# Macaron block: FP4 feed-forward, causal attention, second FP4 feed-forward

A Trainium2 kernel in Tile, and a series of changes to it. Each change is traced through the code, then its result is given.

The 4 x 2048 rows are handled as 32 pairs of 128-row tiles, and a Python-unrolled loop staggers the stages of different pairs: `f1_step` runs the first feed-forward ahead, then attention and the second feed-forward follow for older pairs. Each pair's rows stay in one `xt` tile from `load` to the store in `down2`, with twelve slots for that tag. TensorE multiplies fp16 high and low parts into the PSUM tiles `pu`, `ps` and `po`; VectorE and ScalarE quantise, apply the maximum-shifted softmax and evacuate; GpSimd does the layer-norm root; the SP queue issues the loads, stores and DMA transposes. Tile derives the waits from data accesses and from tile slots, and keeps the first-write order within a tag, and manual edges order Silu against Exp on ScalarE.

## The reference

~~~python
import numpy as np
import jax
import jax.numpy as jnp
def _softmax(x, axis=-1):
    return jax.nn.softmax(x, axis=axis)
def _gelu(x):
    return jax.nn.gelu(x, approximate=True)
def _silu(x):
    return jax.nn.silu(x)
def _sigmoid(x):
    return jax.nn.sigmoid(x)
def _layernorm(x, axis=-1, eps=1e-05):
    m = jnp.mean(x, axis=axis, keepdims=True)
    v = jnp.var(x, axis=axis, keepdims=True)
    return (x - m) / jnp.sqrt(v + eps)
def _scatter_add(tgt, idx, src, axis=0):
    return tgt.at[idx].add(src)
def _segment_sum(src, seg, n):
    return jax.ops.segment_sum(src, seg, n)
kernel_name = 'mk_macaron_d1_jaxref_r4_75b678'
def setup_inputs(seed: int=0):
    np.random.seed(seed)
    _w = jnp.asarray
    def _L0_attn_setup():
        import jax, jax.numpy as jnp
        import numpy as np
        D_MODEL = 256
        D_K = 256
        B = 4
        T = 512
        key = jax.random.key(seed)
        k_x, k_q, k_k, k_v = jax.random.split(key, 4)
        s = 1.0 / np.sqrt(D_MODEL)
        return {'x': jax.random.normal(k_x, (B, T, D_MODEL), dtype=jnp.float32), 'Wq': jax.random.normal(k_q, (D_MODEL, D_K), dtype=jnp.float32) * s, 'Wk': jax.random.normal(k_k, (D_MODEL, D_K), dtype=jnp.float32) * s, 'Wv': jax.random.normal(k_v, (D_MODEL, D_K), dtype=jnp.float32) * s}
    _L0_attn_in = _L0_attn_setup()
    def _L0_ffn_setup():
        import jax, jax.numpy as jnp
        import numpy as np
        BLOCK = 16
        _GRID = jnp.array([0.0, 0.5, 1.0, 1.5, 2.0, 3.0, 4.0, 6.0], dtype=jnp.float32)
        _MID = jnp.array([0.25, 0.75, 1.25, 1.75, 2.5, 3.5, 5.0], dtype=jnp.float32)
        def fp4_quant_dequant(x):
            shape = x.shape
            xb = x.reshape(shape[:-1] + (shape[-1] // BLOCK, BLOCK))
            scale = jnp.max(jnp.abs(xb), axis=-1, keepdims=True) / 6.0
            scale = jnp.maximum(scale, jnp.float32(1e-12))
            xn = xb / scale
            idx = jnp.searchsorted(_MID, jnp.abs(xn))
            q = _GRID[idx] * jnp.sign(xn) * scale
            return q.reshape(shape)
        def fp4_linear(x, w):
            xq = fp4_quant_dequant(x)
            wq = fp4_quant_dequant(w)
            return jnp.einsum('bsk,nk->bsn', xq, wq)
        key = jax.random.key(seed)
        k1, k2, k3, k4 = jax.random.split(key, 4)
        H, I = (256, 704)
        x = jax.random.normal(k1, (4, 1024, H), dtype=jnp.float32)
        w_gate = jax.random.normal(k2, (I, H), dtype=jnp.float32) * 0.02
        w_up = jax.random.normal(k3, (I, H), dtype=jnp.float32) * 0.02
        w_down = jax.random.normal(k4, (H, I), dtype=jnp.float32) * 0.02
        return {'x': x, 'w_gate': w_gate, 'w_up': w_up, 'w_down': w_down}
    _L0_ffn_in = _L0_ffn_setup()
    _d = {'L0_attn_x': _L0_attn_in['x'], 'L0_attn_Wq': _L0_attn_in['Wq'], 'L0_attn_Wk': _L0_attn_in['Wk'], 'L0_attn_Wv': _L0_attn_in['Wv'], 'L0_ffn_w_gate': _L0_ffn_in['w_gate'], 'L0_ffn_w_up': _L0_ffn_in['w_up'], 'L0_ffn_w_down': _L0_ffn_in['w_down']}
    _x0 = _d['L0_attn_x']
    _d['L0_attn_x'] = jax.random.normal(jax.random.fold_in(jax.random.key(seed), 1), (4, 2048, 256), dtype=_x0.dtype)
    del _x0
    return _d
def reference(L0_attn_x, L0_attn_Wq, L0_attn_Wk, L0_attn_Wv, L0_ffn_w_gate, L0_ffn_w_up, L0_ffn_w_down):
    def _L0_attn_ref(x, Wq, Wk, Wv):
        import jax, jax.numpy as jnp
        import numpy as np
        D_MODEL = 256
        D_K = 256
        B = 4
        T = 512
        Q = jnp.einsum('btd,dk->btk', x, Wq)
        K = jnp.einsum('btd,dk->btk', x, Wk)
        V = jnp.einsum('btd,dk->btk', x, Wv)
        scale = 1.0 / jnp.sqrt(jnp.asarray(D_K, dtype=x.dtype))
        scores = jnp.einsum('bqk,bsk->bqs', Q, K) * scale
        t = scores.shape[1]
        causal = jnp.triu(jnp.ones((t, t), dtype=bool), k=1)
        scores = jnp.where(causal[None, :, :], jnp.asarray(-jnp.inf, dtype=scores.dtype), scores)
        weights = jax.nn.softmax(scores, axis=-1)
        return jnp.einsum('bqs,bsk->bqk', weights, V)
    def _L0_ffn_ref(x, w_gate, w_up, w_down):
        import jax, jax.numpy as jnp
        import numpy as np
        BLOCK = 16
        _GRID = jnp.array([0.0, 0.5, 1.0, 1.5, 2.0, 3.0, 4.0, 6.0], dtype=jnp.float32)
        _MID = jnp.array([0.25, 0.75, 1.25, 1.75, 2.5, 3.5, 5.0], dtype=jnp.float32)
        def fp4_quant_dequant(x):
            shape = x.shape
            xb = x.reshape(shape[:-1] + (shape[-1] // BLOCK, BLOCK))
            scale = jnp.max(jnp.abs(xb), axis=-1, keepdims=True) / 6.0
            scale = jnp.maximum(scale, jnp.float32(1e-12))
            xn = xb / scale
            idx = jnp.searchsorted(_MID, jnp.abs(xn))
            q = _GRID[idx] * jnp.sign(xn) * scale
            return q.reshape(shape)
        def fp4_linear(x, w):
            xq = fp4_quant_dequant(x)
            wq = fp4_quant_dequant(w)
            return jnp.einsum('bsk,nk->bsn', xq, wq)
        gate = fp4_linear(x, w_gate)
        y = fp4_linear(x, w_up)
        h = jax.nn.silu(gate) * y
        return fp4_linear(h, w_down)
    x = L0_attn_x
    x = x + 0.5 * _L0_ffn_ref(_layernorm(x, axis=-1), L0_ffn_w_gate, L0_ffn_w_up, L0_ffn_w_down)
    x = x + _L0_attn_ref(_layernorm(x, axis=-1), L0_attn_Wq, L0_attn_Wk, L0_attn_Wv)
    x = x + 0.5 * _L0_ffn_ref(_layernorm(x, axis=-1), L0_ffn_w_gate, L0_ffn_w_up, L0_ffn_w_down)
    return x
_drawn_inputs = setup_inputs
def setup_inputs(seed=0):
    import zlib
    import numpy as np
    out = dict(_drawn_inputs(seed))
    spreads = {}
    factors = {}
    for name, (base, spread) in spreads.items():
        noise = np.random.default_rng([zlib.crc32(name.encode()), seed]).standard_normal(out[name].shape)
        drawn = base * np.exp(spread * noise) if base else spread * noise
        out[name] = jnp.asarray(drawn.astype(out[name].dtype))
    for name, factor in factors.items():
        out[name] = (out[name] * factor).astype(out[name].dtype)
    return out
~~~

## The kernel

This version passes the check below.

~~~python
from contextlib import ExitStack
import concourse.bass as bass
import concourse.tile as tile
from concourse import bass_isa, mybir
from concourse._compat import with_exitstack
F32 = mybir.dt.float32
F16 = mybir.dt.float16
BF16 = mybir.dt.bfloat16
I32 = mybir.dt.int32
U16 = mybir.dt.uint16
AF = mybir.ActivationFunctionType
ALU = mybir.AluOpType
AX = mybir.AxisListType
PSUM = bass.MemoryType.PSUM
P = 128
D = 256
DF = 704
BLK = 16
XB = D // BLK
HB = DF // BLK
UH = DF // 2
G = 512
TPG = G // P
PPG = G // (2 * P)
NKD = 17
PB = 8
FILL = 1
SLACK = 2
DOWN = 2.0**-14
NUDGE = 1.0 + 3.0 * 2.0**-10
ROUND = 1.5 * 2.0**32
UPB = 1.0 + 2.0**-22
FIX = 1.0 - 2.0**-21
C6 = UPB / 6.0
CLAMP = 1e-12 * UPB
EXPO = 0x7F800000
LN2 = 0.6931471805599453
def upper(ap):
    return ap.bitcast(BF16).rearrange("p (n two) -> p n two", two=2)[:, :, 1]
@with_exitstack
def macaron(ctx: ExitStack, tc: tile.TileContext, x, wqT, wkT, wv, wgu, wdn, out):
    nc = tc.nc
    V, S, T, GP, SY = nc.vector, nc.scalar, nc.tensor, nc.gpsimd, nc.sync
    B, N, _ = x.shape
    NG = N // G
    NPR = N // (2 * P)
    const = ctx.enter_context(tc.tile_pool(name="const", bufs=1))
    wguT = const.tile([P, 2, 2, 2 * DF], F16, name="wguT")
    wdT = const.tile([P, 2, NKD, P], F16, name="wdT")
    a16 = const.tile([P, 2, 2, D], F16, name="a16")
    wv16 = const.tile([P, 2, 2, D], F16, name="wv16")
    mask = const.tile([P, P], F32, name="mask")
    mhalf = const.tile([P, 2], F32, name="mhalf")
    GP.memset(mhalf, -0.5)
    GP.memset(mask, 0.0)
    GP.affine_select(
        out=mask, in_=mask, pattern=[[-1, P]], compare_op=ALU.is_ge, fill=-3.0e38,
        base=0, channel_multiplier=1,
    )
    MX_G, MX_U, MX_D, MX_V, MX_A = range(5)
    mx = const.tile([P, 5], F32, name="mx")
    ma = const.tile([P, 5], F32, name="ma")
    eb = const.tile([P, 5], F32, name="eb")
    cw = const.tile([P, 5], F32, name="cw")
    cgu = const.tile([P, 2], F32, name="cgu")
    icu = const.tile([P, 1], F32, name="icu")
    kd = const.tile([P, 1], F32, name="kd")
    ksc = const.tile([P, 2], F32, name="ksc")
    kv = const.tile([P, 1], F32, name="kv")
    def quads(lo, hi):
        while lo < hi:
            c, p0 = divmod(lo, P)
            p1 = min(p0 + {0: 128, 32: 32, 64: 64, 96: 32}[p0], p0 + hi - lo)
            yield c, p0, p1
            lo += p1 - p0
    xp = ctx.enter_context(tc.tile_pool(name="xp", bufs=2))
    fx = ctx.enter_context(tc.tile_pool(name="fx", bufs=2))
    fh = ctx.enter_context(tc.tile_pool(name="fh", bufs=2))
    sm = ctx.enter_context(tc.tile_pool(name="sm", bufs=4))
    ps_gu = ctx.enter_context(tc.tile_pool(name="ps_gu", bufs=2, space=PSUM))
    ps_sc = ctx.enter_context(tc.tile_pool(name="ps_sc", bufs=2, space=PSUM))
    ps_o = ctx.enter_context(tc.tile_pool(name="ps_o", bufs=2, space=PSUM))
    wstack = ExitStack()
    wp = wstack.enter_context(tc.tile_pool(name="wprep", bufs=1))
    gu = wp.tile([P, 11, D], F32, name="gu")
    dn = wp.tile([P, 2, DF], F32, name="dn")
    qt = wp.tile([P, 2, D], F32, name="qt")
    kt = wp.tile([P, 2, D], F32, name="kt")
    vt = wp.tile([P, 2, D], F32, name="vt")
    gbm = wp.tile([P, 11, XB], F32, name="gbm")
    dbm = wp.tile([P, 2, HB], F32, name="dbm")
    gparts = [slice(0, 3), slice(3, 6), slice(6, 9), slice(9, 11)]
    own = const.tile([P, 2, 11], F32, name="own")
    GP.memset(own, 0.0)
    for r0 in range(0, 2 * DF, UH):
        for c, p0, p1 in quads(r0, r0 + UH):
            GP.memset(own[p0:p1, (r0 // UH) % 2, c : c + 1], 1.0)
    def load_gu():
        for c in gparts:
            SY.dma_start(gu[:, c, :], wgu.rearrange("(c p) d -> p c d", p=P)[:, c, :])
    def load_rest():
        SY.dma_start(dn, wdn.rearrange("(c p) d -> p c d", p=P))
        for t, w in ((qt, wqT), (kt, wkT), (vt, wv)):
            SY.dma_start(t, w.rearrange("(c p) d -> p c d", p=P))
    def norms(k, floor):
        GP.partition_all_reduce(ma[:, k], mx[:, k], P, bass_isa.ReduceOp.max)
        V.tensor_scalar(ma[:, k], ma[:, k], floor, None, ALU.max)
        V.tensor_scalar(eb[:, k].bitcast(I32), ma[:, k].bitcast(I32), EXPO, None, ALU.bitwise_and)
        V.tensor_scalar(cw[:, k].bitcast(I32), eb[:, k].bitcast(I32), EXPO, None, ALU.bitwise_xor)
    def block_max(bm, w, nb):
        V.tensor_reduce(
            bm, w.rearrange("p r (k b) -> p r b k", b=nb), AX.X, ALU.max, apply_absolute_value=True
        )
    def quantise(w, bm, rsc, nr, nb, parts, dst, done):
        sx = wp.tile([P, nr, nb], F32, name=f"wsx{nb}")
        inv = wp.tile([P, nr, nb], F32, name=f"winv{nb}")
        f = wp.tile([P, nr, nb * BLK], F16, name=f"wf{nb}")
        V.tensor_scalar(sx, bm, C6, CLAMP, ALU.mult, ALU.max)
        for r in parts:
            V.reciprocal(inv[:, r, :], sx[:, r, :])
            n = r.stop - r.start
            rk = lambda ap: ap[:, r, :].rearrange("p r (k b) -> p r k b", b=nb)
            flat = lambda ap: ap[:, r, :].rearrange("p r n -> p (r n)")
            bc = lambda ap: ap[:, r, None, :].to_broadcast([P, n, BLK, nb])
            V.tensor_tensor(rk(w), rk(w), bc(inv), ALU.mult)
            S.activation(flat(f), upper(flat(w)), AF.Copy, scale=DOWN * NUDGE)
            fr = flat(f).bitcast(U16)
            V.tensor_scalar(fr, fr, ROUND, ROUND, ALU.add, ALU.subtract)
        V.tensor_tensor(sx, sx, rsc, ALU.mult)
        V.tensor_scalar(sx, sx, 2.0**24, None, ALU.mult)
        for r in parts:
            n = r.stop - r.start
            rk = lambda ap: ap[:, r, :].rearrange("p r (k b) -> p r k b", b=nb)
            bc = lambda ap: ap[:, r, None, :].to_broadcast([P, n, BLK, nb])
            V.tensor_tensor(rk(w), rk(f), bc(sx), ALU.mult)
            S.copy(dst[:, r, 0, :], w[:, r, :])
            ins = V.tensor_tensor(dst[:, r, 1, :], w[:, r, :], dst[:, r, 0, :], ALU.subtract)
            done(r)
        return ins
    def prepare_gu():
        rmx = wp.tile([P, 2, 11], F32, name="rmx")
        for c in gparts:
            block_max(gbm[:, c, :], gu[:, c, :], XB)
        V.tensor_reduce(rmx[:, 1, :], gbm, AX.X, ALU.max)
        V.tensor_tensor(rmx[:, 0, :], rmx[:, 1, :], own[:, 0, :], ALU.mult)
        V.tensor_tensor(rmx[:, 1, :], rmx[:, 1, :], own[:, 1, :], ALU.mult)
        V.tensor_reduce(mx[:, 0:2], rmx, AX.X, ALU.max)
        norms(slice(MX_G, MX_U + 1), 6.0 * CLAMP)
        V.tensor_scalar(cgu, eb[:, 0:2], 2.0**-20 * FIX, None, ALU.mult)
        V.reciprocal(icu, cgu[:, 1:2])
        V.tensor_scalar(icu, icu, CLAMP, None, ALU.mult)
        rsc = wp.tile([P, 11], F32, name="rsc")
        V.tensor_scalar(rsc, own[:, 1, :], cw[:, 1:2], None, ALU.mult)
        V.scalar_tensor_tensor(rsc, own[:, 0, :], cw[:, 0:1], rsc, ALU.mult, ALU.add)
        gn = wp.tile([P, 11, 2, D], F16, name="gn")
        def done(r):
            for c in range(r.start, r.stop):
                SY.dma_start_transpose(
                    wguT[:, :, :, c * P : (c + 1) * P].rearrange("p a b t -> p (a b) t"),
                    gn[:, c, :, :].rearrange("p a d -> p (a d)"),
                )
        return quantise(gu, gbm, rsc[:, :, None].to_broadcast([P, 11, XB]), 11, XB, gparts, gn, done)
    def prepare_dn():
        block_max(dbm, dn, HB)
        V.tensor_reduce(mx[:, MX_D : MX_D + 1], dbm, AX.XY, ALU.max)
        norms(slice(MX_D, MX_D + 1), 6.0 * CLAMP)
        V.tensor_tensor(kd, cgu[:, 1:2], eb[:, MX_D : MX_D + 1], ALU.mult)
        V.tensor_scalar(kd, kd, 2.0**-21 * FIX, None, ALU.mult)
        dq = wp.tile([P, 2, 2, DF], F16, name="dq")
        tail = DF - 5 * P
        def done(r):
            m = r.start
            de = wp.tile([P, 2, P], F16, name="de", bufs=2)
            for a in range(2):
                S.copy(de[:, a, :tail], dq[:, m, a, 5 * P :])
                S.copy(de[:, a, tail:], dq[:, m, a, : P - tail])
            SY.dma_start_transpose(wdT[:, m, 0:5, :], dq[:, m, 0, : 5 * P])
            SY.dma_start_transpose(wdT[:, m, 5:10, :], dq[:, m, 1, : 5 * P])
            SY.dma_start_transpose(wdT[:, m, 10:12, :], de.rearrange("p a t -> p (a t)"))
            SY.dma_start_transpose(wdT[:, m, 12:17, :], dq[:, m, 0, P - tail :])
        rsc = cw[:, MX_D : MX_D + 1, None].to_broadcast([P, 2, HB])
        quantise(dn, dbm, rsc, 2, HB, [slice(0, 1), slice(1, 2)], dq, done)
    def prepare_attn():
        at = wp.tile([P, 2, D], F32, name="at")
        for m in range(2):
            pa = ps_o.tile([P, 512], F32, name="po")
            for c in range(2):
                T.matmul(pa[:, :D], qt[:, c, m * P : (m + 1) * P], kt[:, c, :], start=c == 0, stop=c == 1)
            S.copy(at[:, m, :], pa[:, :D])
        V.tensor_reduce(mx[:, MX_V : MX_V + 1], vt, AX.XY, ALU.max, apply_absolute_value=True)
        V.tensor_reduce(mx[:, MX_A : MX_A + 1], at, AX.XY, ALU.max, apply_absolute_value=True)
        norms(slice(MX_V, MX_A + 1), 1e-30)
        V.tensor_scalar(ksc[:, 0:1], eb[:, MX_A : MX_A + 1], 2.0**-21, None, ALU.mult)
        V.tensor_scalar(ksc[:, 1:2], eb[:, MX_A : MX_A + 1], -(2.0**-21), None, ALU.mult)
        V.tensor_scalar(kv, eb[:, MX_V : MX_V + 1], 2.0**-6, None, ALU.mult)
        c13 = wp.tile([P, 2], F32, name="c13")
        V.tensor_scalar(c13, cw[:, MX_V : MX_A + 1], 2.0**12, None, ALU.mult)
        for w16, w, k in ((wv16, vt, 0), (a16, at, 1)):
            S.activation(w16[:, 0, :, :], w, AF.Copy, scale=c13[:, k : k + 1])
            V.scalar_tensor_tensor(w16[:, 1, :, :], w, c13[:, k : k + 1], w16[:, 0, :, :], ALU.mult, ALU.subtract)
    def layernorm(xt, sums, pre):
        nm = sm.tile([P, 2], F32, name=f"{pre}nm")
        sq = sm.tile([P, 2], F32, name=f"{pre}sq")
        xc = fx.tile([P, 2, D], F32, name="xc", bufs=4)
        junk = fx.tile([P, D], BF16, name=f"{pre}junk", bufs=1)
        S.activation(nm, sums, AF.Copy, scale=-1.0 / D)
        for j in range(2):
            S.activation(xc[:, j, :], xt[:, j, :], AF.Identity, bias=nm[:, j : j + 1])
            S.activation(junk, xc[:, j, :], AF.Square, accum_out=sq[:, j : j + 1])
        ve = sm.tile([P, 2], F32, name=f"{pre}ve")
        rs = sm.tile([P, 2], F32, name=f"{pre}rs")
        r2 = sm.tile([P, 2], F32, name=f"{pre}r2")
        GP.tensor_scalar(ve, sq, 1.0 / D, 1e-5, ALU.mult, ALU.add)
        GP.tensor_tensor(rs, ve, mhalf, ALU.pow)
        GP.tensor_tensor(r2, rs, rs, ALU.mult)
        GP.tensor_tensor(r2, r2, ve, ALU.mult)
        GP.tensor_scalar(r2, r2, -0.5, 1.5, ALU.mult, ALU.add)
        GP.tensor_tensor(rs, rs, r2, ALU.mult)
        return xc, rs
    def ffn_x(xc, rs):
        bm = sm.tile([P, 2, XB], F32, name="xbm")
        V.tensor_reduce(
            bm, xc.rearrange("p j (k b) -> p j b k", b=XB), AX.X, ALU.max, apply_absolute_value=True
        )
        sx = sm.tile([P, 2, XB], F32, name="xs")
        inv = sm.tile([P, 2, XB], F32, name="xinv")
        sh = sm.tile([P, 2, XB], BF16, name="xsh")
        sl = sm.tile([P, 2, XB], F16, name="xsl")
        rb = rs[:, :, None].to_broadcast([P, 2, XB])
        V.tensor_tensor(sx, bm, rb, ALU.mult)
        V.tensor_scalar(sx, sx, C6, CLAMP, ALU.mult, ALU.max)
        V.reciprocal(inv, sx)
        V.tensor_tensor(inv, inv, rb, ALU.mult)
        S.activation(sh, sx, AF.Copy, scale=2.0**23)
        V.scalar_tensor_tensor(sl, sx, 2.0**23, sh, ALU.mult, ALU.subtract)
        xk = xc.rearrange("p j (k b) -> p j k b", b=XB)
        V.tensor_tensor(xk, xk, inv[:, :, None, :].to_broadcast([P, 2, BLK, XB]), ALU.mult)
        f = fx.tile([P, 2, D], F16, name="xf")
        fl = f.rearrange("p j d -> p (j d)")
        S.activation(fl, upper(xc.rearrange("p j d -> p (j d)")), AF.Copy, scale=DOWN * NUDGE)
        V.tensor_scalar(fl.bitcast(U16), fl.bitcast(U16), ROUND, ROUND, ALU.add, ALU.subtract)
        q = fx.tile([P, 2, 2, BLK, XB], F16, name="xq", bufs=1)
        gk = f.rearrange("p j (k b) -> p j k b", b=XB)
        for a, sc in ((0, sh), (1, sl)):
            V.tensor_tensor(q[:, :, a], gk, sc[:, :, None, :].to_broadcast([P, 2, BLK, XB]), ALU.mult)
        qT = fx.tile([P, 8, P], F16, name="xqT")
        SY.dma_start_transpose(qT, q.rearrange("p j h k b -> p (j h k b)"))
        return qT
    def ffn_gu(qT):
        h = fh.tile([P, 2, DF], F32, name="h")
        for j in range(2):
            for u in range(2):
                pu = ps_gu.tile([P, 2, 512], F32, name="pu")
                for s in range(2):
                    c0 = (2 * u + s) * UH
                    for c in range(2):
                        for a in range(2):
                            T.matmul(
                                pu[:, s, :UH], qT[:, 4 * j + c, :], wguT[:, a, c, c0 : c0 + UH],
                                start=c == 0 and a == 0, stop=False,
                            )
                    for c in range(2):
                        T.matmul(
                            pu[:, s, :UH], qT[:, 4 * j + 2 + c, :], wguT[:, 0, c, c0 : c0 + UH],
                            start=False, stop=c == 1,
                        )
                sg = fh.tile([P, UH], F32, name="sg")
                silu(S.activation(sg, pu[:, 0, :UH], AF.Silu, scale=cgu[:, 0:1]))
                V.tensor_tensor(h[:, j, u * UH : (u + 1) * UH], sg, pu[:, 1, :UH], ALU.mult)
        return h
    def ffn_h(h):
        bm = sm.tile([P, 2, HB], F32, name="hbm")
        sx = sm.tile([P, 2, HB], F32, name="hs")
        inv = sm.tile([P, 2, HB], F32, name="hinv")
        sh = sm.tile([P, 2, HB], BF16, name="hsh")
        sl = sm.tile([P, 2, HB], F16, name="hsl")
        mt = sm.tile([P, 1], F32, name="hmt")
        et = sm.tile([P, 1], F32, name="het")
        pt = sm.tile([P, 1], F32, name="hpt")
        V.tensor_reduce(bm, h.rearrange("p j (k b) -> p j b k", b=HB), AX.X, ALU.max, apply_absolute_value=True)
        V.tensor_scalar(sx, bm, C6, icu, ALU.mult, ALU.max, accum_out=mt)
        V.reciprocal(inv, sx)
        hk = h.rearrange("p j (k b) -> p j k b", b=HB)
        V.tensor_tensor(hk, hk, inv[:, :, None, :].to_broadcast([P, 2, BLK, HB]), ALU.mult)
        V.tensor_scalar(et.bitcast(I32), mt.bitcast(I32), EXPO, None, ALU.bitwise_and)
        V.tensor_scalar(pt.bitcast(I32), et.bitcast(I32), EXPO, None, ALU.bitwise_xor)
        S.activation(pt, pt, AF.Copy, scale=2.0**22)
        S.activation(sh, sx, AF.Copy, scale=pt)
        V.scalar_tensor_tensor(sl, sx, pt, sh, ALU.mult, ALU.subtract)
        S.activation(et, et, AF.Copy, scale=kd)
        f = fh.tile([P, 2, DF], F16, name="hf", bufs=1)
        fl = f.rearrange("p j n -> p (j n)")
        S.activation(fl, upper(h.rearrange("p j n -> p (j n)")), AF.Copy, scale=DOWN * NUDGE)
        V.tensor_scalar(fl.bitcast(U16), fl.bitcast(U16), ROUND, ROUND, ALU.add, ALU.subtract)
        q = fh.tile([P, 2, 2, BLK, HB], F16, name="hq", bufs=1)
        gk = f.rearrange("p j (k b) -> p j k b", b=HB)
        for a, sc in ((0, sh), (1, sl)):
            V.tensor_tensor(q[:, :, a], gk, sc[:, :, None, :].to_broadcast([P, 2, BLK, HB]), ALU.mult)
        hT = fh.tile([P, 2, 11, P], F16, name="hT")
        for j in range(2):
            SY.dma_start_transpose(hT[:, j, :, :], q[:, j].rearrange("p h k b -> p (h k b)"))
        return hT, et
    chunks = [(i, i) for i in range(5)] + [(i, 5 + i) for i in range(5)]
    chunks += [(5, 10), (5, 11)] + [(6 + i, 12 + i) for i in range(5)]
    def ffn_down(hT, et, xt, sums):
        for j in range(2):
            po = ps_o.tile([P, 512], F32, name="po")
            for n, (a, b) in enumerate(chunks):
                T.matmul(
                    po[:, :D].rearrange("p (m o) -> p m o", m=2), hT[:, j, a, :], wdT[:, :, b, :],
                    start=n == 0, stop=n == NKD - 1,
                )
            V.scalar_tensor_tensor(
                xt[:, j, :], po[:, :D], et, xt[:, j, :], ALU.mult, ALU.add, accum_out=sums[:, j : j + 1]
            )
    def attn_x(xc, rs, h0, xT):
        r11 = sm.tile([P, 2], F32, name="r11")
        GP.tensor_scalar(r11, rs, 2.0**11, None, ALU.mult)
        xs = fx.tile([P, 2, 2, D], F16, name="xs", bufs=1)
        for j in range(2):
            S.activation(xs[:, j, 0, :], xc[:, j, :], AF.Copy, scale=r11[:, j : j + 1])
            V.scalar_tensor_tensor(
                xs[:, j, 1, :], xc[:, j, :], r11[:, j : j + 1], xs[:, j, 0, :], ALU.mult, ALU.subtract
            )
            t = h0 + j
            SY.dma_start_transpose(
                xT[:, :, :, t * P : (t + 1) * P].rearrange("p a b t -> p (a b) t"),
                xs[:, j].rearrange("p a d -> p (a d)"),
            )
    def attn_vy(h0, xT, vv, y16):
        for t in range(h0, h0 + 2):
            pv = ps_o.tile([P, 512], F32, name="po")
            for n, (xh, wh) in enumerate(((0, 0), (0, 1), (1, 0))):
                for c in range(2):
                    T.matmul(
                        pv[:, :D], xT[:, xh, c, t * P : (t + 1) * P], wv16[:, wh, c, :],
                        start=n == 0 and c == 0, stop=n == 2 and c == 1,
                    )
            S.activation(vv[:, t, 0, :D], pv[:, :D], AF.Copy, scale=2.0**-18)
            V.scalar_tensor_tensor(vv[:, t, 1, :D], pv[:, :D], 2.0**-18, vv[:, t, 0, :D], ALU.mult, ALU.subtract)
        cols = slice(h0 * P, (h0 + 2) * P)
        py = ps_o.tile([P, 2, D], F32, name="po")
        for m in range(2):
            for n, (ah, xh) in enumerate(((0, 0), (0, 1), (1, 0))):
                for c in range(2):
                    T.matmul(
                        py[:, m, :], a16[:, ah, c, m * P : (m + 1) * P], xT[:, xh, c, cols],
                        start=n == 0 and c == 0, stop=n == 2 and c == 1,
                    )
        S.activation(y16[:, 0], py, AF.Copy, scale=2.0**-18)
        V.scalar_tensor_tensor(y16[:, 1], py, 2.0**-18, y16[:, 0], ALU.mult, ALU.subtract)
    def attn_scores(q, j, xts, y16):
        L = (q + 1) * P
        sc = ap_.tile([P, N], F32, name="sc")
        mc = sm.tile([P, NG + 1], F32, name="mc")
        k = 0
        for s0 in range(0, L, G):
            w = min(G, L - s0)
            ps = ps_sc.tile([P, 512], F32, name="ps")
            for n, (yh, xh) in enumerate(((0, 0), (0, 1), (1, 0))):
                for dc in range(2):
                    T.matmul(
                        ps[:, :w], y16[:, yh, dc, j * P : (j + 1) * P], xts[s0 // G][:, xh, dc, :w],
                        start=n == 0 and dc == 0, stop=n == 2 and dc == 1,
                    )
            f = w if s0 + w < L else w - P
            if f:
                V.tensor_scalar(
                    sc[:, s0 : s0 + f], ps[:, :f], 1.0, None, ALU.mult, ALU.max, accum_out=mc[:, k : k + 1]
                )
                k += 1
            if f < w:
                V.tensor_tensor_reduce(
                    sc[:, L - P : L], ps[:, f:w], mask, 1.0, -3.0e38, ALU.add, ALU.max, accum_out=mc[:, k : k + 1]
                )
                k += 1
        nb = sm.tile([P, 1], F32, name="nb")
        mr = mc[:, 0:1]
        if k > 1:
            mr = sm.tile([P, 1], F32, name="mr")
            V.tensor_reduce(mr, mc[:, :k], AX.X, ALU.max)
        V.tensor_scalar(nb, mr, ksc[:, 1:2], 15.0 * LN2, ALU.mult, ALU.add)
        return sc, nb
    def attn_exp(q, sc, nb):
        L = (q + 1) * P
        softexp(S.activation(sc[:, :L], sc[:, :L], AF.Exp, bias=nb, scale=ksc[:, 0:1]))
        pTs = []
        for s0 in range(0, L // P, PB):
            n = min(PB, L // P - s0)
            pp = ap_.tile([P, 2, PB * P], F16, name="pp", bufs=2)
            pT = ap_.tile([P, 2, PB, P], F16, name="pT", bufs=4)
            es = sc[:, s0 * P : (s0 + n) * P]
            S.copy(pp[:, 0, : n * P], es)
            V.tensor_tensor(pp[:, 1, : n * P], es, pp[:, 0, : n * P], ALU.subtract)
            if n == PB:
                SY.dma_start_transpose(pT.rearrange("p a s q -> p (a s) q"), pp.rearrange("p a s -> p (a s)"))
            else:
                for hl in range(2):
                    SY.dma_start_transpose(pT[:, hl, :n, :], pp[:, hl, : n * P])
            pTs.append(pT)
        return pTs
    def attn_pv(q, pTs, vvs, xt, sums):
        nblk = q + 1
        po = ps_o.tile([P, 512], F32, name="po")
        for s in range(nblk):
            v = vvs[s // TPG]
            pT = pTs[s // PB]
            sb = s % TPG
            i = s % PB
            T.matmul(po[:, : D + 1], pT[:, 0, i, :], v[:, sb, 0, : D + 1], start=s == 0, stop=False)
            T.matmul(po[:, :D], pT[:, 0, i, :], v[:, sb, 1, :D], start=False, stop=False)
            T.matmul(po[:, : D + 1], pT[:, 1, i, :], v[:, sb, 0, : D + 1], start=False, stop=s == nblk - 1)
        rc = sm.tile([P, 1], F32, name="rc")
        V.reciprocal(rc, po[:, D : D + 1])
        V.tensor_tensor(rc, rc, kv, ALU.mult)
        V.scalar_tensor_tensor(xt, po[:, :D], rc, xt, ALU.mult, ALU.add, accum_out=sums)
    last = {"silu": None, "exp": [None] * SLACK}
    def nosync(ins, before):
        if before is not None:
            tc.add_manual_dep(
                ins.ins, before.ins.name,
                mybir.DependencyInfo(mybir.DependencyClass.NoSync, mybir.DependencyReason.DATA),
                reason="activation tables",
            )
    def silu(ins):
        nosync(ins, last["exp"][-SLACK])
        last["silu"] = ins
    def softexp(ins):
        nosync(ins, last["silu"])
        last["exp"].append(ins)
    prs = [(b, p) for b in range(B) for p in range(NPR)]
    nn = len(prs)
    xt, s1, s2, y16s, ln1, lna, ln2, qT1, qT2, h1, h2, hT1, hT2, scs, pTs, xts, vvs = ({} for _ in range(17))
    def rows(ap, n):
        b, p = prs[n]
        return ap[b, p * 2 * P : (p + 1) * 2 * P, :].rearrange("(j p) d -> p j d", p=P)
    def load(n):
        xt[n] = xp.tile([P, 2, D], F32, name="xt", bufs=12)
        SY.dma_start(xt[n], rows(x, n))
    def ln_first(n):
        s0 = sm.tile([P, 2], F32, name="s0")
        junk = fx.tile([P, D], BF16, name="xjunk", bufs=1)
        for j in range(2):
            S.activation(junk, xt[n][:, j, :], AF.Copy, accum_out=s0[:, j : j + 1])
        ln1[n] = layernorm(xt[n], s0, "f")
    def down1(n):
        s1[n] = sm.tile([P, 2], F32, name="s1")
        ffn_down(*hT1.pop(n), xt[n], s1[n])
    def lnattn(n):
        k = n // PPG
        if n % PPG == 0:
            xts[k] = kvp.tile([P, 2, 2, G], F16, name="xT")
            vvs[k] = kvp.tile([P, TPG, 2, D + 2], F16, name="vv")
            GP.memset(vvs[k][:, :, 0, D : D + 1], 1.0)
        attn_x(*layernorm(xt[n], s1[n], "a"), (n % PPG) * 2, xts[k])
    def vy(n):
        k = n // PPG
        y16s[n] = ap_.tile([P, 2, 2, 2 * P], F16, name="y16")
        attn_vy((n % PPG) * 2, xts[k], vvs[k], y16s[n])
    def ks(n):
        b, p = prs[n]
        return [b * NG + i for i in range(p // PPG + 1)]
    def scores(n, j):
        q = 2 * prs[n][1] + j
        scs[n, j] = attn_scores(q, j, [xts[k] for k in ks(n)], y16s[n])
    def exps(n, j):
        pTs[n, j] = attn_exp(2 * prs[n][1] + j, *scs.pop((n, j)))
    def pv(n, j):
        if j == 0:
            s2[n] = sm.tile([P, 2], F32, name="s2")
        attn_pv(2 * prs[n][1] + j, pTs.pop((n, j)), [vvs[k] for k in ks(n)], xt[n][:, j, :], s2[n][:, j : j + 1])
    def down2(n):
        s3 = sm.tile([P, 2], F32, name="s3")
        ffn_down(*hT2.pop(n), xt[n], s3)
        SY.dma_start(rows(out, n), xt[n])
    def at(n, f, *a):
        if 0 <= n < nn:
            f(n, *a)
    def x1(n):
        qT1[n] = ffn_x(*ln1.pop(n))
    def x2(n):
        qT2[n] = ffn_x(*ln2.pop(n))
    def gu1(n):
        h1[n] = ffn_gu(qT1.pop(n))
    def gu2(n):
        h2[n] = ffn_gu(qT2.pop(n))
    def hh1(n):
        hT1[n] = ffn_h(h1.pop(n))
    def hh2(n):
        hT2[n] = ffn_h(h2.pop(n))
    def lnlast(n):
        ln2[n] = layernorm(xt[n], s2[n], "g")
    f1 = iter(range(nn))
    def f1_step():
        m = next(f1, None)
        if m is None:
            return
        at(m + 2, load)
        at(m + 1, ln_first)
        gu1(m)
        hh1(m)
        at(m - 1, down1)
        at(m + 1, x1)
        if m == nn - 1:
            down1(m)
    load(0)
    load_gu()
    load(1)
    load_rest()
    ln_first(0)
    x1(0)
    with tc.issue_after(prepare_gu().ins):
        next(f1)
        load(2)
        ln_first(1)
        gu1(0)
        x1(1)
        prepare_dn()
        hh1(0)
        f1_step()
        prepare_attn()
    wstack.close()
    kvp = ctx.enter_context(tc.tile_pool(name="kvp", bufs=5))
    ap_ = ctx.enter_context(tc.tile_pool(name="ap", bufs=2))
    for n in range(-1, nn + 4):
        at(n, scores, 0)
        at(n - 2, x2)
        f1_step()
        at(n, exps, 0)
        at(n - 1, pv, 1)
        at(n - 3, down2)
        at(n + 1, lnattn)
        at(n + 1, vy)
        at(n, scores, 1)
        at(n - 1, lnlast)
        at(n - 2, gu2)
        if n < FILL:
            f1_step()
        at(n, exps, 1)
        at(n - 2, hh2)
        at(n, pv, 0)
def _blocked(a, axis):
    import numpy as np
    a = np.moveaxis(np.asarray(a), axis, -1)
    s = a.shape
    a = a.reshape(s[:-1] + (s[-1] // BLK, BLK)).swapaxes(-1, -2).reshape(s)
    return np.ascontiguousarray(np.moveaxis(a, -1, axis))
def _unblocked(a):
    import numpy as np
    s = a.shape
    return np.ascontiguousarray(a.reshape(s[:-1] + (BLK, s[-1] // BLK)).swapaxes(-1, -2).reshape(s))
def layout(L0_attn_x, L0_attn_Wq, L0_attn_Wk, L0_attn_Wv, L0_ffn_w_gate, L0_ffn_w_up, L0_ffn_w_down):
    import numpy as np
    wg = _blocked(_blocked(L0_ffn_w_gate, 0), 1)
    wu = _blocked(_blocked(L0_ffn_w_up, 0), 1)
    return {
        "x": _blocked(L0_attn_x, 2),
        "wqT": np.ascontiguousarray(_blocked(L0_attn_Wq, 0).T),
        "wkT": np.ascontiguousarray(_blocked(L0_attn_Wk, 0).T),
        "wv": _blocked(_blocked(L0_attn_Wv, 0), 1),
        "wgu": np.concatenate([wg[:UH], wu[:UH], wg[UH:], wu[UH:]]),
        "wdn": _blocked(_blocked(L0_ffn_w_down, 0), 1),
    }
def kernel(**inputs):
    import concourse.bacc as bacc
    from concourse.bass_utils import run_bass_kernel_spmd
    arrays = layout(**inputs)
    nc = bacc.Bacc("TRN2", target_bir_lowering=False, num_devices=1)
    aps = {k: nc.dram_tensor(k, a.shape, F32, kind="ExternalInput").ap() for k, a in arrays.items()}
    out = nc.dram_tensor("out", arrays["x"].shape, F32, kind="ExternalOutput").ap()
    with tile.TileContext(nc, schedule_with_timeline_sim=True) as tc:
        macaron(tc, out=out, **aps)
    r = run_bass_kernel_spmd(nc, [arrays], core_ids=[0])
    return _unblocked(r.results[0]["out"])
~~~

## The check

Each version is built for the chip and then run in the instruction-level simulator with its race detector on. The run must end, and the outputs must be finite and agree with the reference within bounds. A version can fail by a data race (a PSUM bank conflict among them), a semaphore race, a deadlock, NaN or inf, wrong values, a read of memory that it has not written, or a refusal by the build. The simulator fills memory that was never written with NaN and refuses most reads of bytes that still belong to an earlier tile. Tile gives a tile its slot at its first write; tiles of one tag take their slots in the order in which the code first writes them, while other ready work may be reordered; a deadlock over slots is found when the kernel is built.

## Change 1, to the kernel above

~~~diff
--- before.py
+++ after.py
@@ -25,7 +25,6 @@
 NKD = 17
 PB = 8
 FILL = 1
-SLACK = 2
 DOWN = 2.0**-14
 NUDGE = 1.0 + 3.0 * 2.0**-10
 ROUND = 1.5 * 2.0**32
@@ -277,11 +276,15 @@
         mt = sm.tile([P, 1], F32, name="hmt")
         et = sm.tile([P, 1], F32, name="het")
         pt = sm.tile([P, 1], F32, name="hpt")
-        V.tensor_reduce(bm, h.rearrange("p j (k b) -> p j b k", b=HB), AX.X, ALU.max, apply_absolute_value=True)
+        for j in range(2):
+            V.tensor_reduce(
+                bm[:, j], h[:, j].rearrange("p (k b) -> p b k", b=HB), AX.X, ALU.max, apply_absolute_value=True
+            )
         V.tensor_scalar(sx, bm, C6, icu, ALU.mult, ALU.max, accum_out=mt)
         V.reciprocal(inv, sx)
-        hk = h.rearrange("p j (k b) -> p j k b", b=HB)
-        V.tensor_tensor(hk, hk, inv[:, :, None, :].to_broadcast([P, 2, BLK, HB]), ALU.mult)
+        for j in range(2):
+            hk = h[:, j].rearrange("p (k b) -> p k b", b=HB)
+            V.tensor_tensor(hk, hk, inv[:, j, None, :].to_broadcast([P, BLK, HB]), ALU.mult)
         V.tensor_scalar(et.bitcast(I32), mt.bitcast(I32), EXPO, None, ALU.bitwise_and)
         V.tensor_scalar(pt.bitcast(I32), et.bitcast(I32), EXPO, None, ALU.bitwise_xor)
         S.activation(pt, pt, AF.Copy, scale=2.0**22)
@@ -414,7 +417,7 @@
         V.reciprocal(rc, po[:, D : D + 1])
         V.tensor_tensor(rc, rc, kv, ALU.mult)
         V.scalar_tensor_tensor(xt, po[:, :D], rc, xt, ALU.mult, ALU.add, accum_out=sums)
-    last = {"silu": None, "exp": [None] * SLACK}
+    last = {"silu": None, "exp": None}
     def nosync(ins, before):
         if before is not None:
             tc.add_manual_dep(
@@ -423,11 +426,11 @@
                 reason="activation tables",
             )
     def silu(ins):
-        nosync(ins, last["exp"][-SLACK])
+        nosync(ins, last["exp"])
         last["silu"] = ins
     def softexp(ins):
         nosync(ins, last["silu"])
-        last["exp"].append(ins)
+        last["exp"] = ins
     prs = [(b, p) for b in range(B) for p in range(NPR)]
     nn = len(prs)
     xt, s1, s2, y16s, ln1, lna, ln2, qT1, qT2, h1, h2, hT1, hT2, scs, pTs, xts, vvs = ({} for _ in range(17))
~~~

The change splits `ffn_h`'s block maximum and its scaling by `inv` into one instruction per row half, and makes each `silu` follow the latest Exp instead of the one before it. Two things are to be checked: whether the new `silu` edges form no cycle with the `softexp` edges and the tile slots, and whether the per-`j` views of `bm`, `h` and `inv` cover the same elements as before.

`silu` reads `last["exp"]` and `softexp` reads `last["silu"]`, each set by an instruction already traced. In iteration n the Silus of `f1_step` follow the Exp of `exps(n-1, 1)`, the Exp of `exps(n, 0)` follows them, and `gu2` follows that Exp. Every such edge points forward in code order, so a circle needs a slot that is freed later in the code than it is wanted.

The `hT` tag has one: `hh1(m)` finds both slots full and takes the one that `down1(m-1)` frees, called after it. `down1(m-1)` reads `hT1[m-1]`, runs no Silu or Exp, and its `po` tiles stand behind `pv(n-1, 0)`. It waits for nothing in `hh1(m)`, so no circle forms.

`h[:, j]` holds 704 = 16 x 44 values. `"p (k b) -> p b k"` reduces 16 of them for each of 44 blocks into `bm[:, j]`, and both calls precede the whole-tile read for `sx`. `inv[:, j, None, :]` is repeated over the 16 positions, so element k*44+b of half j meets its own block's factor.

Verdict: it passes the check.

Result: the version passed the check.

## Change 2, to the kernel above

~~~diff
--- before.py
+++ after.py
@@ -24,7 +24,7 @@
 PPG = G // (2 * P)
 NKD = 17
 PB = 8
-FILL = 1
+FILL = 0
 SLACK = 2
 DOWN = 2.0**-14
 NUDGE = 1.0 + 3.0 * 2.0**-10
@@ -455,7 +455,7 @@
         attn_x(*layernorm(xt[n], s1[n], "a"), (n % PPG) * 2, xts[k])
     def vy(n):
         k = n // PPG
-        y16s[n] = ap_.tile([P, 2, 2, 2 * P], F16, name="y16")
+        y16s[n] = ap_.tile([P, 2, 2, 2 * P], F16, name="y16", bufs=3)
         attn_vy((n % PPG) * 2, xts[k], vvs[k], y16s[n])
     def ks(n):
         b, p = prs[n]
@@ -522,18 +522,18 @@
     wstack.close()
     kvp = ctx.enter_context(tc.tile_pool(name="kvp", bufs=5))
     ap_ = ctx.enter_context(tc.tile_pool(name="ap", bufs=2))
-    for n in range(-1, nn + 4):
+    for n in range(-2, nn + 4):
         at(n, scores, 0)
         at(n - 2, x2)
         f1_step()
         at(n, exps, 0)
         at(n - 1, pv, 1)
-        at(n - 3, down2)
-        at(n + 1, lnattn)
-        at(n + 1, vy)
+        at(n + 2, lnattn)
+        at(n + 2, vy)
         at(n, scores, 1)
         at(n - 1, lnlast)
         at(n - 2, gu2)
+        at(n - 3, down2)
         if n < FILL:
             f1_step()
         at(n, exps, 1)
~~~

The change runs `lnattn` and `vy` two pairs ahead, starts the loop at -2 with `FILL` 0, gives `y16` three buffers and moves `down2` after `gu2`. Two things are to be checked: whether a `kvp` slot's last `pv` reader can finish before `lnattn` writes the next group there, and whether the two `hT` slots are freed by `down1` and `down2` without waiting on a later `hT`.

Group k takes its `xT` and `vv` in `lnattn(2k)`, which now runs in iteration 2k-2. With five slots, group g+5 replaces group g in iteration 2g+8. The tightest case is g = 4b, the first group of batch b: it is read until `pv(8b+7, 1)`, in iteration 8b+8. That is the same iteration, but `at(n - 1, pv, 1)` stands before `at(n + 2, lnattn)` and waits only for work earlier in the code, so the slot is released first.

From n = 0 on, `f1_step` runs m = n+6. When `hh1(n+6)` writes, the two `hT` slots hold `hT1[n+5]` and `hT2[n-3]`. `down1(n+5)` frees the first; its `po` tiles stand behind `pv(n-1, 0)`, and `s1[n+2]` to `s1[n+5]` fit four slots. `hh2(n-2)` takes the slot of `down2(n-3)`, called before it, whose `po` tiles stand behind `down1(n+5)`, `pv(n-1, 1)` and `vy(n+2)`. None of these reads a later `hT`.

`load(n+8)` makes twelve live `xt` tiles, since `down2(n-4)` belongs to iteration n-1.

Verdict: it passes the check.

Result: the version passed the check.

## Change 3, to the kernel above

~~~diff
--- before.py
+++ after.py
@@ -25,7 +25,6 @@
 NKD = 17
 PB = 8
 FILL = 1
-SLACK = 2
 DOWN = 2.0**-14
 NUDGE = 1.0 + 3.0 * 2.0**-10
 ROUND = 1.5 * 2.0**32
@@ -414,7 +413,7 @@
         V.reciprocal(rc, po[:, D : D + 1])
         V.tensor_tensor(rc, rc, kv, ALU.mult)
         V.scalar_tensor_tensor(xt, po[:, :D], rc, xt, ALU.mult, ALU.add, accum_out=sums)
-    last = {"silu": None, "exp": [None] * SLACK}
+    last = {"silu": None, "exp": None}
     def nosync(ins, before):
         if before is not None:
             tc.add_manual_dep(
@@ -423,11 +422,11 @@
                 reason="activation tables",
             )
     def silu(ins):
-        nosync(ins, last["exp"][-SLACK])
+        nosync(ins, last["exp"])
         last["silu"] = ins
     def softexp(ins):
         nosync(ins, last["silu"])
-        last["exp"].append(ins)
+        last["exp"] = ins
     prs = [(b, p) for b in range(B) for p in range(NPR)]
     nn = len(prs)
     xt, s1, s2, y16s, ln1, lna, ln2, qT1, qT2, h1, h2, hT1, hT2, scs, pTs, xts, vvs = ({} for _ in range(17))
@@ -522,7 +521,7 @@
     wstack.close()
     kvp = ctx.enter_context(tc.tile_pool(name="kvp", bufs=5))
     ap_ = ctx.enter_context(tc.tile_pool(name="ap", bufs=2))
-    for n in range(-1, nn + 4):
+    for n in range(-2, nn + 4):
         at(n, scores, 0)
         at(n - 2, x2)
         f1_step()
~~~

The change makes each `silu` follow the latest Exp rather than the one before it, and starts the main loop one iteration earlier, which adds calls of `f1_step`. Two things are to be checked: whether the twelve `xt` slots serve the longer lead of `load` over `down2` without a circular wait, and whether the tighter `silu` and `softexp` edges remain satisfiable together with the tile slots.

The loop runs two steps in each of iterations -2, -1 and 0, so from n = 1 `f1_step` has m = n+7 and calls `load(n+9)`. From n = 3 tiles `xt[n-3]` to `xt[n+8]` hold all twelve slots, and the load waits for `down2(n-3)`, later in the same iteration. In iteration n the `po` tiles ahead of that call belong to `down1(n+6)` and `pv(n-1, 1)`; `vy(n+1)` comes after it. `down1(n+6)` needs an `s1` slot, freed by the `nm` activation of `lnattn(n+2)`, which reads only `s1[n+2]` and needs an `nm` slot that `lnattn(n-2)` freed; the `nm` of `lnattn(n+1)`, first written before it, is as free to run early. None of these reads `xt[n+9]`, so the load gets its slot.

`silu` and `softexp` each point to an instruction traced earlier. The Silus behind `hT2[n-3]` lie in iteration n-1 and follow the Exp of `exps(n-1, 0)`. `pv(n-1, 1)` needs the Exp of `exps(n-1, 1)`, which follows those Silus. The `nm` activation carries no such edge. The chain that frees `xt[n-3]` therefore never meets a Silu or Exp of iteration n.

Verdict: it passes the check.

Result: the version passed the check.

## Change 4, on top of change 2

~~~diff
--- before.py
+++ after.py
@@ -277,11 +277,15 @@
         mt = sm.tile([P, 1], F32, name="hmt")
         et = sm.tile([P, 1], F32, name="het")
         pt = sm.tile([P, 1], F32, name="hpt")
-        V.tensor_reduce(bm, h.rearrange("p j (k b) -> p j b k", b=HB), AX.X, ALU.max, apply_absolute_value=True)
+        for j in range(2):
+            V.tensor_reduce(
+                bm[:, j], h[:, j].rearrange("p (k b) -> p b k", b=HB), AX.X, ALU.max, apply_absolute_value=True
+            )
         V.tensor_scalar(sx, bm, C6, icu, ALU.mult, ALU.max, accum_out=mt)
         V.reciprocal(inv, sx)
-        hk = h.rearrange("p j (k b) -> p j k b", b=HB)
-        V.tensor_tensor(hk, hk, inv[:, :, None, :].to_broadcast([P, 2, BLK, HB]), ALU.mult)
+        for j in range(2):
+            hk = h[:, j].rearrange("p (k b) -> p k b", b=HB)
+            V.tensor_tensor(hk, hk, inv[:, j, None, :].to_broadcast([P, BLK, HB]), ALU.mult)
         V.tensor_scalar(et.bitcast(I32), mt.bitcast(I32), EXPO, None, ALU.bitwise_and)
         V.tensor_scalar(pt.bitcast(I32), et.bitcast(I32), EXPO, None, ALU.bitwise_xor)
         S.activation(pt, pt, AF.Copy, scale=2.0**22)
@@ -296,7 +300,7 @@
         gk = f.rearrange("p j (k b) -> p j k b", b=HB)
         for a, sc in ((0, sh), (1, sl)):
             V.tensor_tensor(q[:, :, a], gk, sc[:, :, None, :].to_broadcast([P, 2, BLK, HB]), ALU.mult)
-        hT = fh.tile([P, 2, 11, P], F16, name="hT")
+        hT = fh.tile([P, 2, 11, P], F16, name="hT", bufs=3)
         for j in range(2):
             SY.dma_start_transpose(hT[:, j, :, :], q[:, j].rearrange("p h k b -> p (h k b)"))
         return hT, et
@@ -455,7 +459,7 @@
         attn_x(*layernorm(xt[n], s1[n], "a"), (n % PPG) * 2, xts[k])
     def vy(n):
         k = n // PPG
-        y16s[n] = ap_.tile([P, 2, 2, 2 * P], F16, name="y16", bufs=3)
+        y16s[n] = ap_.tile([P, 2, 2, 2 * P], F16, name="y16")
         attn_vy((n % PPG) * 2, xts[k], vvs[k], y16s[n])
     def ks(n):
         b, p = prs[n]
~~~

The change splits `ffn_h`'s block maximum and scaling by row half, gives `hT` three buffers and returns `y16` to its pool's two. Two things are to be checked: whether `bm` and `inv` are indexed so that each half uses its own block scales, and whether `scores(n, 1)` can release its `y16` slot without depending on the `vy(n + 2)` that waits for it.

`bm` and `inv` are [P, 2, 44], and `h[:, j]` has 704 = 16 x 44 values. The rearrangement `"p (k b) -> p b k"` reduces the 16 values of each block into `bm[:, j]`; both halves are written before `sx` and `mt` read `bm`. The product takes `inv[:, j, None, :]` repeated over 16 positions against `h[:, j]`, so each half meets its own 44 factors.

When `vy(n+2)` is reached, the two `y16` slots hold `y16s[n]` and `y16s[n+1]`. Its first write, `S.activation(y16[:, 0], py, AF.Copy, scale=2.0**-18)`, waits for the last matmul of `scores(n, 1)`, which stands after it in the code.

`scores(n, 1)` reads `y16s[n]` and `xT` columns of pairs up to n, written in iteration n-2 or before. Its `sc` slot is freed by `exps(n-1, 1)` in iteration n-1, and its `ps` tiles come from `ps_sc`. It takes no `po` tile, so `py` holding one does not stop it. The slot is released without anything from `vy(n+2)`.

Verdict: it passes the check.

Result: the version passed the check.

## Change 5, on top of change 2

~~~diff
--- before.py
+++ after.py
@@ -24,7 +24,7 @@
 PPG = G // (2 * P)
 NKD = 17
 PB = 8
-FILL = 0
+FILL = 2
 SLACK = 2
 DOWN = 2.0**-14
 NUDGE = 1.0 + 3.0 * 2.0**-10
@@ -296,7 +296,7 @@
         gk = f.rearrange("p j (k b) -> p j k b", b=HB)
         for a, sc in ((0, sh), (1, sl)):
             V.tensor_tensor(q[:, :, a], gk, sc[:, :, None, :].to_broadcast([P, 2, BLK, HB]), ALU.mult)
-        hT = fh.tile([P, 2, 11, P], F16, name="hT")
+        hT = fh.tile([P, 2, 11, P], F16, name="hT", bufs=3)
         for j in range(2):
             SY.dma_start_transpose(hT[:, j, :, :], q[:, j].rearrange("p h k b -> p (h k b)"))
         return hT, et
~~~

The change raises `FILL` from 0 to 2, so that iterations 0 and 1 also call `f1_step` twice, and gives `hT` three buffers. Two things are to be checked: whether `down2` can free an `xt` slot for `load` without depending, through the order of the `po` and `xc` tiles, on that load, and whether the four `s1` slots suffice for the lead of `down1` over `lnattn`.

The prelude takes m = 0 and 1, and iterations -2 to 1 now take two steps each, m = 2 to 9. Iteration 2 runs m = 10 and calls `load(12)` while `xt[0]` to `xt[11]` hold the twelve slots. The first slot to return is that of `xt[0]`, after `down2(0)` in iteration 3.

In iteration 3 the order is `f1_step` with m = 11, `lnattn(5)`, `vy(5)`, then `down2(0)`. `down2(0)` cannot first-write its `po` before `vy(5)` has written its own. `vy(5)` multiplies the `xT` columns that `lnattn(5)` makes from its `xc`. That `xc` stands behind the `xc` of `ln_first(12)`, called in m = 11, which reads `xt[12]`. `xt[12]` waits for `load(12)`, and `load(12)` waits for `down2(0)`: the circle closes.

`down1(8)` in m = 9 makes `s1[4]` to `s1[8]` live in code order, five for four slots. `s1[4]` is read only by the `nm` activation of `lnattn(4)`, which needs an `nm` slot that `lnattn(0)` freed. It can run early, so `s1` is no part of the circle.

Verdict: it deadlocks.

Result: the version deadlocked.

~~~text
DeadlockException: Deadlock detected!
Tile xt_2476 (needed by I-2477, InstDMACopy from kernel.py::439) is waiting for a slot of tag 'xt' (without tag= or offset=, a tile's tag is its name) of pool 'xp' (bufs=12); all of that tag's slots are held by xt_1053, xt_126, xt_1290, xt_132, xt_1478, xt_1740, xt_1947, xt_2235, xt_246, xt_430, xt_637, xt_877.
Tile vv_6019 (needed by I-6020, InstMemset from kernel.py::454) is waiting for a slot of tag 'vv' (without tag= or offset=, a tile's tag is its name) of pool 'kvp' (bufs=5); all of that tag's slots are held by vv_1662, vv_2677, vv_3687, vv_4833, vv_814.
[cut]
~~~

## Change 6, on top of change 4

~~~diff
--- before.py
+++ after.py
@@ -24,7 +24,7 @@
 PPG = G // (2 * P)
 NKD = 17
 PB = 8
-FILL = 0
+FILL = 2
 SLACK = 2
 DOWN = 2.0**-14
 NUDGE = 1.0 + 3.0 * 2.0**-10
@@ -459,7 +459,7 @@
         attn_x(*layernorm(xt[n], s1[n], "a"), (n % PPG) * 2, xts[k])
     def vy(n):
         k = n // PPG
-        y16s[n] = ap_.tile([P, 2, 2, 2 * P], F16, name="y16")
+        y16s[n] = ap_.tile([P, 2, 2, 2 * P], F16, name="y16", bufs=3)
         attn_vy((n % PPG) * 2, xts[k], vvs[k], y16s[n])
     def ks(n):
         b, p = prs[n]
~~~

The change raises `FILL` from 0 to 2, adding a second `f1_step` to iterations 0 and 1, and gives `y16` three buffers. Two things are to be checked: whether the four `s1` slots serve `down1` running further ahead of `lnattn`, and whether the `down2` that frees an `xt` slot can run without any tile ordered behind the `ln_first` of the load waiting for that slot.

`down1(8)` belongs to m = 9, the second step of iteration 1, and `lnattn(3)` is the last one traced before it. Tiles `s1[4]` to `s1[8]` are five for four slots. The only reader of `s1[4]` is `S.activation(nm, sums, AF.Copy, scale=-1.0 / D)` in `lnattn(4)`. That needs `down1(4)`, from m = 5, and an `nm` slot freed when `lnattn(0)` wrote its `xc`. It can run ahead of its place, so this wait ends.

Iterations -2 to 1 take m = 2 to 9, and iteration 2 takes m = 10 with `load(12)`. All twelve `xt` slots hold `xt[0]` to `xt[11]`, and the first release is `down2(0)` in iteration 3.

There the code calls `ln_first(12)` in m = 11, then `lnattn(5)`, `vy(5)` and `down2(0)`. The `po` tiles of `down2(0)` follow those of `vy(5)`. `vy(5)` reads `xT` columns made from the `xc` of `lnattn(5)`, and this `xc` follows that of `ln_first(12)`, which reads `xt[12]`. `load(12)` waits for `down2(0)`, and `down2(0)` waits for `load(12)`: a deadlock.

Verdict: it deadlocks.

Result: the version deadlocked.

~~~text
DeadlockException: Deadlock detected!
Tile xt_2496 (needed by I-2497, InstDMACopy from kernel.py::443) is waiting for a slot of tag 'xt' (without tag= or offset=, a tile's tag is its name) of pool 'xp' (bufs=12); all of that tag's slots are held by xt_1061, xt_126, xt_1300, xt_132, xt_1490, xt_1754, xt_1963, xt_2253, xt_246, xt_432, xt_641, xt_883.
Tile vv_6065 (needed by I-6066, InstMemset from kernel.py::458) is waiting for a slot of tag 'vv' (without tag= or offset=, a tile's tag is its name) of pool 'kvp' (bufs=5); all of that tag's slots are held by vv_1676, vv_2699, vv_3717, vv_4871, vv_820.
[cut]
~~~

## Change 7, on top of change 3

~~~diff
--- before.py
+++ after.py
@@ -509,19 +509,14 @@
     ln_first(0)
     x1(0)
     with tc.issue_after(prepare_gu().ins):
-        next(f1)
-        load(2)
-        ln_first(1)
-        gu1(0)
-        x1(1)
+        f1_step()
         prepare_dn()
-        hh1(0)
         f1_step()
         prepare_attn()
     wstack.close()
     kvp = ctx.enter_context(tc.tile_pool(name="kvp", bufs=5))
     ap_ = ctx.enter_context(tc.tile_pool(name="ap", bufs=2))
-    for n in range(-2, nn + 4):
+    for n in range(-1, nn + 4):
         at(n, scores, 0)
         at(n - 2, x2)
         f1_step()
~~~

The change replaces the hand-ordered first step of the prelude with a whole `f1_step()` call ahead of `prepare_dn`, and starts the main loop at -1 instead of -2. Two things are to be checked: whether every `s1` tile is written by `down1` before `lnattn` reads it, and whether everything that the first `hh1` reads, `kd` included, is written before that read.

The prelude runs m = 0 and m = 1, and the second of these calls `down1(0)`. Iteration -1 starts with m = 2, which calls `down1(1)`, before `at(n + 1, lnattn)` reads `s1[0]`. From n = 1 on m = n+5, so `down1(n+4)` stands ahead of `lnattn(n+1)`, and `s1[n+1]` to `s1[n+4]` fill four slots. The line `if m == nn - 1` covers the last pair. Each `s1` is written before it is read.

`kd` is written only in `prepare_dn`, by `V.tensor_tensor(kd, cgu[:, 1:2], eb[:, MX_D : MX_D + 1], ALU.mult)` and the scaling after it. The first `f1_step()` now stands before `prepare_dn()` and, for m = 0, includes `hh1(0)`. That calls `ffn_h`, which reads `icu`, already made by `prepare_gu`, and then issues `S.activation(et, et, AF.Copy, scale=kd)`.

Dependencies follow traced order, so this read has no earlier writer, and the later write is held behind it. `issue_after` orders only against `prepare_gu`. The activation reads `kd` unwritten.

Verdict: it reads memory that it has not written, or goes out of bounds.

Result: the version read memory that it had not written, or went out of bounds.

~~~text
RuntimeError: Attempt to read data for sbuf tensor kd_75 (id: 18) accessed memory that's uninitialized
~~~
